# Input stage: key/value weight centring on the tensor engine, chunk bounds, last-tile load; finish stage: output stores moved to another queue

A Trainium2 kernel in raw Bass, reviewed for correctness before it was run.

## The reference

~~~python
import numpy as np
import jax
import jax.numpy as jnp
def _softmax(x, axis=-1):
    return jax.nn.softmax(x, axis=axis)
def _gelu(x):
    return jax.nn.gelu(x, approximate=True)
def _silu(x):
    return jax.nn.silu(x)
def _sigmoid(x):
    return jax.nn.sigmoid(x)
def _layernorm(x, axis=-1, eps=1e-05):
    m = jnp.mean(x, axis=axis, keepdims=True)
    v = jnp.var(x, axis=axis, keepdims=True)
    return (x - m) / jnp.sqrt(v + eps)
def _scatter_add(tgt, idx, src, axis=0):
    return tgt.at[idx].add(src)
def _segment_sum(src, seg, n):
    return jax.ops.segment_sum(src, seg, n)
kernel_name = 'mk_gps_d1_gnn_r8_e88e23'
def setup_inputs(seed: int=0):
    np.random.seed(seed)
    _w = jnp.asarray
    def _rec_inputs():
        import jax
        import jax.numpy as jnp
        _gk = jax.random.key(seed)
        x = -0.0003713 + 1 * jax.random.normal(jax.random.fold_in(_gk, 1), (6250, 256), jnp.float32)
        src = jax.random.randint(jax.random.fold_in(_gk, 2), (100000,), 0, 6250, jnp.int32)
        dst = jax.random.randint(jax.random.fold_in(_gk, 3), (100000,), 0, 6250, jnp.int32)
        _o = jnp.argsort(dst, stable=True)
        src = src[_o]
        dst = dst[_o]
        return (x, src, dst)
    x, src, dst = _rec_inputs()
    def _L0_gnn_setup():
        import jax, jax.numpy as jnp
        import numpy as np
        N, E = (6250, 100000)
        NFEAT, NHID, NCLASS, HEADS = (256, 256, 64, 4)
        NEG_SLOPE = 0.2
        def gat_conv(x, src, dst, W, a_src, a_dst, b):
            H, C = a_src.shape
            h = (x @ W).reshape(-1, H, C)
            alpha_s = jnp.einsum('nhc,hc->nh', h, a_src)
            alpha_d = jnp.einsum('nhc,hc->nh', h, a_dst)
            e = jax.nn.leaky_relu(alpha_s[src] + alpha_d[dst], NEG_SLOPE)
            m = jax.ops.segment_max(e, dst, num_segments=N)
            ex = jnp.exp(e - m[dst])
            s = jax.ops.segment_sum(ex, dst, num_segments=N)
            alpha = ex / (s[dst] + 1e-16)
            out = jax.ops.segment_sum(h[src] * alpha[:, :, None], dst, num_segments=N)
            return out.reshape(-1, H * C) + b
        key = jax.random.key(seed)
        ks = jax.random.split(key, 12)
        glorot = lambda k, shape: jax.random.normal(k, shape, jnp.float32) * jnp.sqrt(2.0 / (shape[0] + shape[-1]))
        x = jax.random.normal(ks[0], (N, NFEAT), jnp.float32)
        edge_index = jax.random.randint(ks[1], (2, E), 0, N, jnp.int64)
        W1 = glorot(ks[2], (NFEAT, HEADS * NCLASS))
        att_src1 = glorot(ks[3], (HEADS, NCLASS))
        att_dst1 = glorot(ks[4], (HEADS, NCLASS))
        b1 = jnp.zeros((HEADS * NCLASS,), jnp.float32)
        W2 = glorot(ks[5], (NHID, HEADS * NCLASS))
        att_src2 = glorot(ks[6], (HEADS, NCLASS))
        att_dst2 = glorot(ks[7], (HEADS, NCLASS))
        b2 = jnp.zeros((HEADS * NCLASS,), jnp.float32)
        return {'x': x, 'edge_index': edge_index, 'W1': W1, 'att_src1': att_src1, 'att_dst1': att_dst1, 'b1': b1, 'W2': W2, 'att_src2': att_src2, 'att_dst2': att_dst2, 'b2': b2}
    _L0_gnn_all = _L0_gnn_setup()
    _L0_gnn_in = {k: v for k, v in _L0_gnn_all.items() if k in ('W1', 'att_src1', 'att_dst1', 'b1', 'W2', 'att_src2', 'att_dst2', 'b2')}
    del _L0_gnn_all
    def _L0_mix_setup():
        import jax, jax.numpy as jnp
        import numpy as np
        HEADS = 8
        DIM_HEAD = 64
        EPS = 1e-05
        def _inst_norm_lastdim(t):
            mu = jnp.mean(t, axis=-1, keepdims=True)
            var = jnp.mean(jnp.square(t - mu), axis=-1, keepdims=True)
            return (t - mu) * jax.lax.rsqrt(var + EPS)
        key = jax.random.key(seed)
        k1, k2, k3, k4 = jax.random.split(key, 4)
        b, n, dim = (4, 1024, 256)
        inner = HEADS * DIM_HEAD
        x = jax.random.normal(k1, (b, n, dim), dtype=jnp.float32)
        Wqkv = jax.random.normal(k2, (3 * inner, dim), dtype=jnp.float32) * (1.0 / np.sqrt(dim))
        Wout = jax.random.normal(k3, (dim, inner), dtype=jnp.float32) * (1.0 / np.sqrt(inner))
        bout = jax.random.normal(k4, (dim,), dtype=jnp.float32) * 0.01
        return {'x': x, 'Wqkv': Wqkv, 'Wout': Wout, 'bout': bout}
    _L0_mix_all = _L0_mix_setup()
    _L0_mix_in = {k: v for k, v in _L0_mix_all.items() if k in ('Wqkv', 'Wout', 'bout')}
    del _L0_mix_all
    def _L0_ffn_setup():
        import jax, jax.numpy as jnp
        import numpy as np
        B, S, H, F, E, K = (8, 512, 256, 512, 16, 2)
        EPS = 1e-05
        key = jax.random.key(seed)
        ks = jax.random.split(key, 9)
        sc = 0.02
        return {'x': jax.random.normal(ks[0], (B, S, H), dtype=jnp.float32), 'gate_w': jax.random.normal(ks[1], (H, E), dtype=jnp.float32) * sc, 'gate_b': jnp.zeros((E,), dtype=jnp.float32), 'w1': jax.random.normal(ks[2], (E, H, F), dtype=jnp.float32) * sc, 'b1': jnp.zeros((E, F), dtype=jnp.float32), 'w2': jax.random.normal(ks[3], (E, F, H), dtype=jnp.float32) * sc, 'b2': jnp.zeros((E, H), dtype=jnp.float32), 'gamma': jnp.ones((H,), dtype=jnp.float32), 'beta': jnp.zeros((H,), dtype=jnp.float32)}
    _L0_ffn_all = _L0_ffn_setup()
    _L0_ffn_in = {k: v for k, v in _L0_ffn_all.items() if k in ('gate_w', 'gate_b', 'w1', 'b1', 'w2', 'b2', 'gamma', 'beta')}
    del _L0_ffn_all
    return {'x': x, 'src': src, 'dst': dst, 'L0_gnn_W1': _L0_gnn_in['W1'], 'L0_gnn_att_src1': _L0_gnn_in['att_src1'], 'L0_gnn_att_dst1': _L0_gnn_in['att_dst1'], 'L0_gnn_b1': _L0_gnn_in['b1'], 'L0_gnn_W2': _L0_gnn_in['W2'], 'L0_gnn_att_src2': _L0_gnn_in['att_src2'], 'L0_gnn_att_dst2': _L0_gnn_in['att_dst2'], 'L0_gnn_b2': _L0_gnn_in['b2'], 'L0_mix_Wqkv': _L0_mix_in['Wqkv'], 'L0_mix_Wout': _L0_mix_in['Wout'], 'L0_mix_bout': _L0_mix_in['bout'], 'L0_ffn_gate_w': _L0_ffn_in['gate_w'], 'L0_ffn_gate_b': _L0_ffn_in['gate_b'], 'L0_ffn_w1': _L0_ffn_in['w1'], 'L0_ffn_b1': _L0_ffn_in['b1'], 'L0_ffn_w2': _L0_ffn_in['w2'], 'L0_ffn_b2': _L0_ffn_in['b2'], 'L0_ffn_gamma': _L0_ffn_in['gamma'], 'L0_ffn_beta': _L0_ffn_in['beta']}
def reference(x, src, dst, L0_gnn_W1, L0_gnn_att_src1, L0_gnn_att_dst1, L0_gnn_b1, L0_gnn_W2, L0_gnn_att_src2, L0_gnn_att_dst2, L0_gnn_b2, L0_mix_Wqkv, L0_mix_Wout, L0_mix_bout, L0_ffn_gate_w, L0_ffn_gate_b, L0_ffn_w1, L0_ffn_b1, L0_ffn_w2, L0_ffn_b2, L0_ffn_gamma, L0_ffn_beta):
    import jax
    import jax.numpy as jnp
    def _L0_gnn_ref(x, edge_index, W1, att_src1, att_dst1, b1, W2, att_src2, att_dst2, b2):
        import jax, jax.numpy as jnp
        import numpy as np
        N, E = (6250, 100000)
        NFEAT, NHID, NCLASS, HEADS = (256, 256, 64, 4)
        NEG_SLOPE = 0.2
        def gat_conv(x, src, dst, W, a_src, a_dst, b):
            H, C = a_src.shape
            h = (x @ W).reshape(-1, H, C)
            alpha_s = jnp.einsum('nhc,hc->nh', h, a_src)
            alpha_d = jnp.einsum('nhc,hc->nh', h, a_dst)
            e = jax.nn.leaky_relu(alpha_s[src] + alpha_d[dst], NEG_SLOPE)
            m = jax.ops.segment_max(e, dst, num_segments=N)
            ex = jnp.exp(e - m[dst])
            s = jax.ops.segment_sum(ex, dst, num_segments=N)
            alpha = ex / (s[dst] + 1e-16)
            out = jax.ops.segment_sum(h[src] * alpha[:, :, None], dst, num_segments=N)
            return out.reshape(-1, H * C) + b
        loops = jnp.arange(N, dtype=edge_index.dtype)
        src = jnp.concatenate([edge_index[0], loops])
        dst = jnp.concatenate([edge_index[1], loops])
        x0 = jax.nn.relu(gat_conv(x, src, dst, W1, att_src1, att_dst1, b1))
        x2 = gat_conv(x0, src, dst, W2, att_src2, att_dst2, b2)
        return x2
    def _L0_mix_ref(x, Wqkv, Wout, bout):
        import jax, jax.numpy as jnp
        import numpy as np
        HEADS = 8
        DIM_HEAD = 64
        EPS = 1e-05
        def _inst_norm_lastdim(t):
            mu = jnp.mean(t, axis=-1, keepdims=True)
            var = jnp.mean(jnp.square(t - mu), axis=-1, keepdims=True)
            return (t - mu) * jax.lax.rsqrt(var + EPS)
        b, n, dim = x.shape
        qkv = jnp.einsum('bnc,fc->bnf', x, Wqkv)
        q, k, v = jnp.split(qkv, 3, axis=-1)
        def to_heads(t):
            return t.reshape(b, n, HEADS, DIM_HEAD).transpose(0, 2, 1, 3)
        q, k, v = (to_heads(q), to_heads(k), to_heads(v))
        k = _inst_norm_lastdim(k)
        v = _inst_norm_lastdim(v)
        dots = jnp.einsum('bhnd,bhne->bhde', k, v)
        out = jnp.einsum('bhnd,bhde->bhne', q, dots) / n
        out = out.transpose(0, 2, 1, 3).reshape(b, n, HEADS * DIM_HEAD)
        return jnp.einsum('bnf,cf->bnc', out, Wout) + bout
    def _L0_ffn_ref(x, gate_w, gate_b, w1, b1, w2, b2, gamma, beta):
        import jax, jax.numpy as jnp
        import numpy as np
        B, S, H, F, E, K = (8, 512, 256, 512, 16, 2)
        EPS = 1e-05
        gate_logits = x @ gate_w + gate_b
        topk_vals, topk_idx = jax.lax.top_k(gate_logits, K)
        topk_w = jax.nn.softmax(topk_vals, axis=-1)
        h = jax.nn.relu(jnp.einsum('bsh,ehf->bsef', x, w1) + b1)
        expert_out = jnp.einsum('bsef,efh->bseh', h, w2) + b2
        sel = jnp.take_along_axis(expert_out, topk_idx[:, :, :, None], axis=2)
        moe = jnp.sum(topk_w[..., None] * sel, axis=2)
        y = x + moe
        mu = jnp.mean(y, axis=-1, keepdims=True)
        var = jnp.var(y, axis=-1, keepdims=True)
        return (y - mu) / jnp.sqrt(var + EPS) * gamma + beta
    edge_index = jnp.stack([src, dst])
    xn = _layernorm(x, axis=-1)
    x = x + _L0_gnn_ref(xn, edge_index, L0_gnn_W1, L0_gnn_att_src1, L0_gnn_att_dst1, L0_gnn_b1, L0_gnn_W2, L0_gnn_att_src2, L0_gnn_att_dst2, L0_gnn_b2) + _L0_mix_ref(xn[None], L0_mix_Wqkv, L0_mix_Wout, L0_mix_bout)[0]
    x = x + _L0_ffn_ref(_layernorm(x, axis=-1)[None], L0_ffn_gate_w, L0_ffn_gate_b, L0_ffn_w1, L0_ffn_b1, L0_ffn_w2, L0_ffn_b2, L0_ffn_gamma, L0_ffn_beta)[0]
    return x
_drawn_inputs = setup_inputs
def setup_inputs(seed=0):
    import zlib
    import numpy as np
    out = dict(_drawn_inputs(seed))
    spreads = {'L0_gnn_b1': (0.0, 0.1),
     'L0_gnn_b2': (0.0, 0.1),
     'L0_ffn_gate_b': (0.0, 0.1),
     'L0_ffn_b1': (0.0, 0.757),
     'L0_ffn_b2': (0.0, 0.1),
     'L0_ffn_gamma': (1.0, 0.2),
     'L0_ffn_beta': (0.0, 0.1)}
    factors = {'L0_gnn_att_dst1': 3.846,
     'L0_gnn_att_src2': 3.878,
     'L0_gnn_att_dst2': 8.0,
     'L0_mix_bout': 6.023}
    for name, (base, spread) in spreads.items():
        noise = np.random.default_rng([zlib.crc32(name.encode()), seed]).standard_normal(out[name].shape)
        drawn = base * np.exp(spread * noise) if base else spread * noise
        out[name] = jnp.asarray(drawn.astype(out[name].dtype))
    for name, factor in factors.items():
        out[name] = (out[name] * factor).astype(out[name].dtype)
    return out
~~~

## The kernel before

This version passed the check below.

Parts that the change does not touch are left out, as marked.

~~~python
from contextlib import ExitStack
import numpy as np
import concourse.bass as bass
from concourse import mybir
F32 = mybir.dt.float32
BF16 = mybir.dt.bfloat16
I32 = mybir.dt.int32
I16 = mybir.dt.int16
U32 = mybir.dt.uint32
ALU = mybir.AluOpType
ACT = mybir.ActivationFunctionType
AX = mybir.AxisListType
ds = bass.ds
P = 128
N = 6250
E = 100000
C = 256
H = 4
CH = C // H
NT = (N + P - 1) // P
LAST = N - (NT - 1) * P
KT = 8
CE = KT * P
SLOTS = 3
NC = -(-E // CE)
FULL = E // CE
REST = (E - FULL * CE) // KT
GW = C + H
HW = C + 2 * H
MH = 8
MD = 64
MI = MH * MD
EPS = 1e-5
SLOPE = 0.2
FAR = 60.0
BIG = 3e38
SPREAD = 1024.0
NX = 16
FF = 512
A2 = 2 * N
XT = (A2 + NX * (P - 1)) // P
LEAD = (2, 1)
assert (E - FULL * CE) % KT == 0 and REST < P
def hold(eng, sem, value, tick):
    eng.wait_ge(sem, value)
    eng.sem_inc(tick, 1)
class Chain:
    def __init__(self, eng, sem):
        self.eng, self.sem, self.base, self.n = eng, sem, 0, 0
    def link(self, ins):
        self.n += 1
        ins.then_inc(self.sem, 1)
        self.eng.wait_ge(self.sem, self.base + self.n)
    def hold(self, ins, tick):
        self.n += 1
        ins.then_inc(self.sem, 1)
        hold(self.eng, self.sem, self.base + self.n, tick)
    def at(self, base):
        self.base, self.n = base, 0
def rows_of(i):
    return LAST if isinstance(i, int) and i == NT - 1 else P
def skewed(eng, n, period, head, tail, stages):
# ... lines 63 to 79 left out
BUFS = 4
# ... lines 81 to 88 left out
def build(nc, a, out):
    dram = {}
    def scratch(name, shape, dt=F32):
        dram[name] = nc.dram_tensor(name, shape, dt, kind="Internal").ap()
# ... lines 93 to 100 left out
    weights_in = nc.alloc_semaphore(name="weights_in")
    firsts = [{n: nc.alloc_semaphore(name=f"ahead{l}_{n}") for n in ("idx_in0", "idx_in1", "idx_in2", *[f"g_in{q}" for q in range(LEAD[l])])} for l in range(2)]
    with ExitStack() as top:
        def sb(name, shape, dt=F32, ctx=top):
            return ctx.enter_context(nc.sbuf_tensor(name, shape, dt))
        def stage(program, *args):
            own = []
            def sem(name):
                own.append(nc.alloc_semaphore(name=name))
# ... lines 110 to 125 left out
        with ExitStack() as gnn:
# ... lines 127 to 158 left out
            with ExitStack() as edge:
                G = sb("gathered", [P, SLOTS, KT, GW], F32, edge)
# ... lines 161 to 176 left out
def bound_values(dve, chain, s, ps, ident, acc, dtab, own, peak, parts, wide, places):
# ... lines 178 to 182 left out
    chain.link(dve.tensor_tensor(ends[0:LAST, 0:H], ends[0:LAST, 0:H], acc[0:LAST, NT - 1, C:GW], ALU.max))
    dve.tensor_scalar(ends[:, H:2 * H], low[:], -1.0, None, ALU.mult).then_inc(s["ends"], 1)
    dve.wait_ge(s["bounds_turned"], 1)
    chain.link(dve.tensor_reduce(head[:], ps[0:2 * H, 0:P], AX.X, ALU.max))
    dve.tensor_scalar(diag[:], ident[0:2 * H, 0:2 * H], head[:, 0:1], None, ALU.mult).then_inc(s["diagonal"], 1)
    chain.link(dve.tensor_tensor(own[:], acc[:, 0:NT + 2, C:GW], dtab[:, 0:NT + 2, :], ALU.add))
    dve.scalar_tensor_tensor(own[:], own[:], SLOPE, own[:], ALU.mult, ALU.max)
    split(chain, parts, dtab[:, 0:NT + 2, :], rest, 0)
    dve.wait_ge(s["bounds_spread"], 1)
    chain.link(dve.tensor_copy(ends_all[:], ps[:, 256:256 + 2 * H]))
    chain.link(dve.tensor_tensor(spread[:], ends_all[:, 0:H], ends_all[:, H:2 * H], ALU.add))
# ... lines 194 to 202 left out
def inputs(nc, a, srcp, codes_d, xnT_d, table, partition, ident, identb, ones, iota, eps, code, lower, upper, first_tile, passes,
           acc, dtab, dotsT, wext, attention_weights, spaces, idx, G, ahead, own, peak, parts, wide, sem):
    with ExitStack() as ctx:
        def sb(name, shape, dt=F32):
            return ctx.enter_context(nc.sbuf_tensor(name, shape, dt))
        def pb(name, shape):
            return ctx.enter_context(nc.psum_tensor(name, shape, F32))
        iota_i = sb("iota_i", [P, P], I32)
        partition_i = sb("partition_i", [P, 1], I32)
        zero_i = sb("zero_i", [P, KT], I32)
        free, late = spaces
        flat = free[:].rearrange("p e a f -> p e (a f)")
        by_chunk_i, rel_c, residue_c = (flat[0:NC, e].bitcast(I32) for e in range(3))
        low, high, code_f = (flat[0:NC, e] for e in range(3, 6))
        code_c = sb("code_c", [NC, CE], I16)
        ends = sb("ends", [P, 2])
        rows = sb("rows", [1, 2 * P])
        rows_i = sb("rows_i", [1, P], I32)
        start_i = sb("start_i", [1, P], I32)
        spread_row = sb("spread_row", [1, NC])
        span = sb("span", [1, P])
        due = sb("due", [1, P])
        due_i = sb("due_i", [1, P], I32)
        least = sb("least", [1, 1])
        count = sb("count", [1, 1])
        count_i = sb("count_i", [1, 1], I32)
        base = sb("base", [P, NC])
        wkvT, wq, woutT, wext1 = attention_weights
        att = sb("att0", [P, 2, C])
        attw = sb("attw0", [P, 2, C])
        att1 = sb("att1", [P, 2, C])
        wkv = late[:, 0:2].rearrange("p e a f -> p (e a f)").rearrange("p (k c) -> p k c", c=C)
        wmean = sb("wmean", [P, 2 * MH])
        wout = late[:, 2]
        x = late[:, 3].rearrange("p a f -> p (a f)").rearrange("p (k c) -> p k c", c=C)
        st = sb("st", [P, 2, 6])
        mv = sb("mv", [P, 2, 2])
        rs = sb("rs", [P, 2, 2])
        xn = sb("xn", [P, 2, C])
        xnT = late[:, 4].rearrange("p a f -> p (a f)").rearrange("p (b k f) -> p b k f", b=BUFS, k=2)
        psX = pb("psX", [P, 2, 512])
        psH = pb("psH", [P, 2, 512])
        psE = pb("psE", [P, 512])
        psC = pb("psC", [P, 2, 512])
        places = bound_places(sb)
        s = {n: sem("i_" + n) for n in ("x_in0", "x_in1", "x_in2", "x_in3", "xT_out0", "xT_out1", "xT_out2", "xT_out3", "xT_ps", "xT", "h_ps", "h_out",
                                        "h_stored", "stats", "root", "xn", "first", "norm", "tick",
                                        "filled", "dst_in", "src_stored", "codes_stored", "consts", "steps", "turned", "rowed", "spread", "tiled", "zeroed",
                                        "coded", "spread_codes", "codes_turned", "codes_moved",
                                        "bounds_steps", "ends", "bounds_turned", "diagonal", "bounds_spread", "w0_in", "w1_in", "w_mix_in", "w_steps", "w_columns", "w_turned", "w_moved")}
        block = ctx.enter_context(nc.Block())
        @block.sync
        def _(sp):
            def load(i, q):
                r = rows_of(i)
                if later(i, BUFS):
                    sp.wait_ge(s["xn"], i - BUFS + 1)
                sp.dma_start(x[0:r, q, :], a["x"][ds(i * P, r), :]).then_inc(s[f"x_in{q}"], 16)
            def store_x(i, q):
                sp.wait_ge(s["xT"], i + 1)
                sp.dma_start(xnT_d[ds(i, 1), :, :].rearrange("o p f -> (o p) f"), xnT[:, q, :, :].rearrange("p k f -> p (k f)")).then_inc(s[f"xT_out{q}"], 16)
            tiles(sp, (0, load), (4, store_x))
            sp.wait_ge(s["src_stored"], 32)
            for q in range(SLOTS):
                sp.dma_start(idx[:, q, :], srcp[q * CE:(q + 1) * CE].rearrange("(p t) -> p t", t=KT)).then_inc(ahead[f"idx_in{q}"], 16)
            sp.wait_ge(s["coded"], 1)
            sp.dma_start(codes_d.rearrange("(c e) -> c e", e=CE), code_c[:]).then_inc(s["codes_stored"], 16)
            for q in range(BUFS):
                sp.wait_ge(s[f"xT_out{q}"], 16 * uses(q))
            sp.wait_ge(s["codes_stored"], 16)
        @block.gpsimd
        def _(pool):
# ... lines 275 to 282 left out
            pool.wait_ge(s["filled"], 2)
            pool.dma_start(by_chunk_i[0:FULL, :], a["dst"][0:FULL * CE].rearrange("(k e) -> k e", e=CE)).then_inc(s["dst_in"], 16)
            pool.dma_start(by_chunk_i[FULL:NC, 0:REST * KT], a["dst"][FULL * CE:E].rearrange("(k e) -> k e", k=1)).then_inc(s["dst_in"], 16)
            pool.dma_start(srcp[E:NC * CE].rearrange("(p t) -> p t", t=KT), zero_i[0:P - REST, :]).then_inc(s["src_stored"], 16)
            pool.dma_start(srcp[0:E].rearrange("(p f) -> p f", p=P // 4), a["src"].rearrange("(p f) -> p f", p=P // 4)).then_inc(s["src_stored"], 16)
            pool.dma_start(wkv[:], a["L0_mix_Wqkv"][MI:3 * MI, :].rearrange("(k p) c -> p k c", p=P)).then_inc(s["w_mix_in"], 16)
            pool.dma_start(wout[:], a["L0_mix_Wout"].rearrange("(k p) c -> p k c", p=P)).then_inc(s["w_mix_in"], 16)
            pool.dma_start(wq, a["L0_mix_Wqkv"][0:MI, :].rearrange("(k p) c -> p k c", p=P)).then_inc(s["w_mix_in"], 16)
            pool.dma_start(wext1[:, :, 0:C], a["L0_gnn_W2"].rearrange("(k p) n -> p k n", p=P)).then_inc(s["w1_in"], 16)
            pool.dma_start(att1[:, 0, :], a["L0_gnn_att_src2"].rearrange("(o h) c -> o (h c)", o=1).to_broadcast([P, C])).then_inc(s["w1_in"], 16)
            pool.dma_start(att1[:, 1, :], a["L0_gnn_att_dst2"].rearrange("(o h) c -> o (h c)", o=1).to_broadcast([P, C])).then_inc(s["w1_in"], 16)
            def store_h(i, q):
                pool.wait_ge(s["h_out"], i * 2 + 2)
# ... lines 296 to 304 left out
        def _(dve):
            chain, first, norm = Chain(dve, s["steps"]), Chain(dve, s["first"]), Chain(dve, s["norm"])
            weights = Chain(dve, s["w_steps"])
            dve.memset(zero_i[:], 0).then_inc(s["filled"], 1)
            dve.memset(by_chunk_i[:], 1 << 20).then_inc(s["filled"], 1)
            dve.memset(acc[:, NT:NT + 2, :], 0.0)
            dve.memset(acc[:, NT + 2, :], 1.0)
            dve.memset(dtab[:, NT:NT + 3, :], 0.0)
            dve.memset(dotsT[:], 0.0)
            dve.memset(ends[:], 0.0)
            dve.wait_ge(s["consts"], 1)
            dve.tensor_copy(iota[:], iota_i[:])
            dve.tensor_copy(partition[:], partition_i[:])
            dve.tensor_copy(identb[:], ident[:])
            dve.wait_ge(s["w0_in"], 48)
            attention_columns(dve, weights, wext, att, attw)
            dve.sem_inc(s["w_columns"], 1)
            def stats(i, q):
                first.at(i)
                dve.wait_ge(s[f"x_in{q}"], (i - q) * 16 // BUFS + 16)
                first.hold(dve.bn_stats(st[:, q % 2, :], x[:, q, :]), s["tick"])
                dve.bn_aggr(mv[:, q % 2, :], st[:, q % 2, :]).then_inc(s["stats"], 1)
            def normalise(i, q):
                norm.at(i)
                dve.wait_ge(s["root"], i + 1)
                norm.link(dve.reciprocal(rs[:, q % 2, 1:2], rs[:, q % 2, 0:1]))
                if later(i, 2):
                    dve.wait_ge(s["xT_ps"], i - 1)
                dve.tensor_scalar(xn[:, q % 2, :], x[:, q, :], mv[:, q % 2, 0:1], rs[:, q % 2, 1:2], ALU.subtract, ALU.mult).then_inc(s["xn"], 1)
            tiles(dve, (2, normalise), (0, stats))
            dve.wait_ge(s["dst_in"], 32)
            chain.link(dve.tensor_copy(low[:], by_chunk_i[:]))
            chain.link(dve.tensor_scalar(high[:], low[:], float(1 << 19), -float(1 << 20), ALU.is_ge, ALU.mult))
            chain.link(dve.tensor_tensor(high[:], high[:], low[:], ALU.add))
            chain.link(dve.tensor_reduce(ends[0:NC, 0:1], low[:], AX.X, ALU.min))
            dve.tensor_reduce(ends[0:NC, 1:2], high[:], AX.X, ALU.max).then_inc(s["tiled"], 1)
            chain.link(dve.tensor_scalar(rel_c[:], low[:], ends[0:NC, 0:1], None, ALU.subtract))
            chain.link(dve.tensor_scalar(residue_c[:], by_chunk_i[:], P - 1, None, ALU.bitwise_and))
            chain.link(dve.tensor_scalar(rel_c[:], rel_c[:], 7, None, ALU.arith_shift_right))
            dve.wait_ge(s["tiled"], 1)
            dve.tensor_copy(high[:], residue_c[:])
            chain.link(dve.tensor_copy(low[:], rel_c[:]))
            dve.scalar_tensor_tensor(code_f[:], low[:], SPREAD, high[:], ALU.mult, ALU.add).then_inc(s["spread_codes"], 1)
            chain.link(dve.scalar_tensor_tensor(low[:], low[:], float(P), high[:], ALU.mult, ALU.add))
            dve.tensor_scalar(code_c[:].rearrange("c (k p) -> c p k", k=KT), low[:].rearrange("c (p k) -> c p k", k=KT), float(1 << 14), None, ALU.min).then_inc(s["coded"], 1)
            dve.wait_ge(s["turned"], 1)
            chain.link(dve.tensor_copy(rows[:], psE[0:1, 0:2 * P]))
            chain.link(dve.tensor_copy(rows_i[:], rows[:, 0:P]))
# ... lines 353 to 360 left out
            chain.link(dve.tensor_scalar(due_i[:], due_i[:], 1, None, ALU.arith_shift_right))
            chain.link(dve.tensor_scalar(due_i[:], due_i[:], P, None, ALU.mult))
            chain.link(dve.tensor_copy(due[:], due_i[:]))
            chain.link(dve.tensor_tensor(due[:, 0:NC], rows[:, 0:NC], due[:, 0:NC], ALU.subtract))
            chain.link(dve.tensor_reduce(least[:], due[:, 1:NC], AX.X, ALU.min))
            chain.link(dve.tensor_scalar(least[:], least[:], 0.0, None, ALU.is_lt))
            chain.link(dve.tensor_copy(count[:], count_i[:]))
            chain.link(dve.scalar_tensor_tensor(least[:], count[:], 0.0, least[:], ALU.is_gt, ALU.max))
            chain.link(dve.tensor_scalar(least[:], least[:], 1.0, None, ALU.add))
            dve.tensor_tensor(passes[:], count[:], least[:], ALU.add)
            dve.wait_ge(s["w1_in"], 48)
            attention_columns(dve, weights, wext1, att1, attw)
            dve.wait_ge(s["w_moved"], 6)
            for kc in range(2):
                w = wkvT[:, kc, :, :].rearrange("p a (g d) -> p (a g) d", d=MD)
                weights.link(dve.tensor_reduce(wmean[:], w, AX.X, ALU.add))
                weights.link(dve.tensor_scalar(wmean[:], wmean[:], 1.0 / MD, None, ALU.mult))
                weights.link(dve.tensor_tensor(w, w, wmean[:].rearrange("p (g d) -> p g d", d=1).to_broadcast([P, 2 * MH, MD]), ALU.subtract))
            dve.wait_ge(s["spread"], 1)
            chain.link(dve.tensor_copy(base[:], psE[:, 2 * P:2 * P + NC]))
            dve.tensor_scalar(lower[:], base[:], partition[:, 0:1], None, ALU.is_le)
            dve.tensor_scalar(upper[:], base[:], partition[:, 0:1], None, ALU.is_gt)
            dve.wait_ge(s["h_out"], 2 * NT)
            bound_values(dve, Chain(dve, s["bounds_steps"]), s, psH[:, 0], ident, acc, dtab, own, peak, parts, wide, places)
        @block.scalar
        def _(act):
            act.dma_start(wext[:, :, 0:C], a["L0_gnn_W1"].rearrange("(k p) n -> p k n", p=P)).then_inc(s["w0_in"], 16)
            act.dma_start(att[:, 0, :], a["L0_gnn_att_src1"].rearrange("(o h) c -> o (h c)", o=1).to_broadcast([P, C])).then_inc(s["w0_in"], 16)
            act.dma_start(att[:, 1, :], a["L0_gnn_att_dst1"].rearrange("(o h) c -> o (h c)", o=1).to_broadcast([P, C])).then_inc(s["w0_in"], 16)
            act.wait_ge(s["consts"], 1)
            def project(i, q):
# ... lines 392 to 397 left out
            def turned(i, q):
                act.wait_ge(s["xT_ps"], i + 1)
                if later(i, BUFS):
                    act.wait_ge(s[f"xT_out{q}"], (i - q) * 16 // BUFS)
                act.activation(xnT[:, q, :, :].rearrange("p k f -> p (k f)"), psX[:, q % 2, 0:2 * P], ACT.Copy).then_inc(s["xT"], 1)
            tiles(act, (0, root), (2, turned), (3, project))
            for g in range(6):
                act.wait_ge(s["w_turned"], g + 1)
                if g < 4:
                    kc, q = g // 2, g % 2
                    act.activation(wkvT[:, kc, q, :], psX[:, g % 2, :], ACT.Copy).then_inc(s["w_moved"], 1)
                else:
                    act.activation(woutT[:, :, (g - 4) * P:(g - 3) * P], psX[:, g % 2, :].rearrange("p (k f) -> p k f", k=4), ACT.Copy).then_inc(s["w_moved"], 1)
            act.wait_ge(s["codes_turned"], 1)
            for b in range(2):
# ... lines 413 to 415 left out
        def _(pe):
# ... lines 417 to 422 left out
                ins.then_inc(s["h_ps"], 1)
            def turn(i, q):
                pe.wait_ge(s["xn"], i + 1)
                if later(i, 2):
                    pe.wait_ge(s["xT"], i - 1)
                for kc in range(2):
                    ins = pe.transpose(psX[:, q % 2, kc * P:(kc + 1) * P], xn[:, q % 2, kc * P:(kc + 1) * P], ident[:])
                ins.then_inc(s["xT_ps"], 1)
            pe.wait_ge(s["consts"], 1)
            pe.wait_ge(s["w_columns"], 1)
            tiles(pe, (2, turn), (3, project))
            pe.wait_ge(s["w_mix_in"], 48)
            pe.wait_ge(s["xT"], NT)
            for g in range(6):
                if g > 1:
                    pe.wait_ge(s["w_moved"], g - 1)
                for j in range(4):
                    if g < 4:
                        kc, q = g // 2, g % 2
                        ins = pe.transpose(psX[:, g % 2, j * P:(j + 1) * P], wkv[:, 4 * q + j, kc * P:(kc + 1) * P], ident[:])
                    else:
                        ins = pe.transpose(psX[:, g % 2, j * P:(j + 1) * P], wout[:, g - 4, j * P:(j + 1) * P], ident[:])
                ins.then_inc(s["w_turned"], 1)
            pe.wait_ge(s["tiled"], 1)
            pe.transpose(psE[0:1, 0:P], ends[:, 0:1], ident[:])
            pe.transpose(psE[0:1, P:2 * P], ends[:, 1:2], ident[:]).then_inc(s["turned"], 1)
            pe.wait_ge(s["spread_codes"], 1)
            for t in range(KT):
                ins = pe.transpose(psC[:, t // 4, t % 4 * NC:(t % 4 + 1) * NC], code_f[:].rearrange("c (p t) -> c t p", t=KT)[:, t], ident[0:NC, 0:NC])
            ins.then_inc(s["codes_turned"], 1)
            pe.wait_ge(s["rowed"], 1)
            pe.matmul(psE[:, 2 * P:2 * P + NC], ones[0:1, :], spread_row[:], start=True, stop=True).then_inc(s["spread"], 1)
            pe.wait_ge(s["ends"], 1)
            pe.transpose(psH[0:2 * H, 0, 0:P], places[1][:], ident[:]).then_inc(s["bounds_turned"], 1)
            pe.wait_ge(s["diagonal"], 1)
            pe.matmul(psH[:, 0, 256:256 + 2 * H], ones[0:2 * H, :], places[3][:], start=True, stop=True).then_inc(s["bounds_spread"], 1)
def attention_columns(dve, chain, wext, att, attw):
    for j in range(2):
# ... lines 461 to 469 left out
def bounds(nc, layer, ident, ones, acc, dtab, own, peak, parts, wide, table, idx, G, ahead, mixing, sem):
    with ExitStack() as ctx:
        def sb(name, shape, dt=F32):
            return ctx.enter_context(nc.sbuf_tensor(f"{name}_{layer}", shape, dt))
        places = bound_places(sb)
        ends, diag = places[1], places[3]
        ps = ctx.enter_context(nc.psum_tensor(f"bd_ps{layer}", [P, 512], F32))
        if mixing:
            dotsT, woutT, wq, zmix, mixM = mixing
            psZ = ctx.enter_context(nc.psum_tensor("bd_psZ", [P, 2, 512], F32))
            psM = ctx.enter_context(nc.psum_tensor("bd_psM", [P, 512], F32))
# ... lines 481 to 505 left out
        def _(pe):
            if mixing:
                for hp in range(4):
                    ins = pe.matmul(psZ[:, hp // 2, (hp % 2) * C:(hp % 2 + 1) * C], dotsT[:, hp, :], woutT[:, hp, :], start=True, stop=True)
                ins.then_inc(s["values_mixed"], 1)
            pe.wait_ge(s["ends"], 1)
            pe.transpose(ps[0:2 * H, 0:P], ends[:], ident[:]).then_inc(s["bounds_turned"], 1)
            pe.wait_ge(s["diagonal"], 1)
            pe.matmul(ps[:, 256:256 + 2 * H], ones[0:2 * H, :], diag[:], start=True, stop=True).then_inc(s["bounds_spread"], 1)
            if mixing:
                pe.wait_ge(s["zmix"], 1)
# ... lines 517 to 523 left out
def maxima(nc, layer, srcp, table, ident, identb, iota, own, peak, parts, wide, windows, sem):
    with ExitStack() as ctx:
        def sb(name, shape, dt=F32):
            return ctx.enter_context(nc.sbuf_tensor(f"{name}_{layer}", shape, dt))
        def pb(name, shape, dt=F32):
            return ctx.enter_context(nc.psum_tensor(f"{name}_{layer}", shape, dt))
# ... lines 530 to 535 left out
        G = sb("mx_gathered", [P, KT, GW])
# ... lines 537 to 563 left out
        def _(sp):
            def step(g, c):
                sp.wait_ge(s["read"], g + 1)
                sp.dma_start(idx[:], srcp[ds(c * CE, CE)].rearrange("(p t) -> p t", t=KT)).then_inc(s["idx_in"], 16)
            with far(sp):
                passes_over(sp, lambda r: None, step)
# ... lines 570 to 579 left out
        def _(dve):
            chain = Chain(dve, s["steps"])
            STEPS = 10
# ... lines 583 to 652 left out
def gat_edges(nc, layer, srcp, table, idx, G, ahead, codes_d, partition, iota, acc, own, peak, parts, windows, attention, last, sem):
    with ExitStack() as ctx:
        def sb(name, shape, dt=F32):
            return ctx.enter_context(nc.sbuf_tensor(f"{name}_{layer}", shape, dt))
        def pb(name, shape, dt=F32):
            return ctx.enter_context(nc.psum_tensor(f"{name}_{layer}", shape, dt))
# ... lines 659 to 732 left out
        PER_STORE = 16 if attention else 32
# ... lines 734 to 764 left out
        def _(sp):
            def next_load(r):
                for c in range(NC, NC + SLOTS):
                    q = c % SLOTS
                    hold(sp, s["logits"], r * NC + c + 1, s["tick"])
                    sp.dma_start(idx[:, q, :], srcp[q * CE:(q + 1) * CE].rearrange("(p t) -> p t", t=KT)).then_inc(s[f"idx_in{q}"], 16)
            def load(g, c, q, par, use):
                if isinstance(c, int) and c < SLOTS:
                    return
                hold(sp, s["logits"], g + 1, s["tick"])
                sp.dma_start(idx[:, q, :], srcp[ds(c * CE, CE)].rearrange("(p t) -> p t", t=KT)).then_inc(s[f"idx_in{q}"], 16)
            def load_codes(g, c, q, par, use):
                hold(sp, s["hotT"], g + 1, s["tick"])
                sp.dma_start(codes[:, par, :], codes_d[ds(c * CE, CE)].rearrange("(o e) -> o e", o=1).to_broadcast([P, CE])).then_inc(s[f"codes_in{par}"], 16)
            sp.sem_inc(s["stored"], PER_STORE)
            if attention:
# ... lines 781 to 787 left out
            else:
                def load_x(t, i, b, use):
                    n = rows_of(i)
                    sp.wait_ge(s["mixed"], t + 1)
                    sp.dma_start(x[b][0:n, :], a["x"][ds(i * P, n), :]).then_inc(s[f"x_in{b}"], 16)
                    sp.dma_start(xnT[b], xnT_d[ds(i, 1), :, :].rearrange("o p f -> (o p) f")).then_inc(s[f"x_in{b}"], 16)
                rounds = chunks(sp, new_pass(sp), next_load, (0, load), (-1, load_codes), (6, load_x, True), head=SLOTS)
            for q in range(SLOTS):
# ... lines 796 to 798 left out
        def _(pool):
            steps = Chain(pool, s["dest_steps"])
            def dests():
                pool.tensor_scalar(dest[:], iota[0:1, 0:NT], behind[:, 0:1], float(NT + 2), ALU.add, ALU.min).then_inc(s["dests"], 1)
            def gather_rows(q):
                for k in range(KT):
# ... lines 805 to 829 left out
        def _(dve):
# ... lines 831 to 834 left out
            dve.sem_inc(s["hotT"], 2)
            dve.tensor_tensor(own[:], own[:], peak[:], ALU.subtract).then_inc(s["own"], 1)
            for q in range(SLOTS):
                dve.tensor_copy(psA[:, q, 512 - P:512], iota[:]).then_inc(s["columns"], 1)
# ... lines 839 to 845 left out
            STEPS = 1
# ... lines 847 to 854 left out
            def edge_logits(g, c, q, par, use):
                logit.at(g * 2)
                dve.wait_ge(s["targets"], g + 1)
                dve.tensor_reduce(both[:], psD.rearrange("p k c h -> p k h c"), AX.X, ALU.add).then_inc(s["target_read"], 1)
                dve.wait_ge(s["target_read"], g + 2)
                dve.wait_ge(s[f"g_in{q}"], 16 * KT * use + 16 * KT)
                logit.link(dve.tensor_tensor(z[:], target, G[:, q, :, C:GW], ALU.add))
                logit.link(dve.scalar_tensor_tensor(z[:], z[:], SLOPE, z[:], ALU.mult, ALU.max))
                dve.tensor_tensor(t[:], z[:], maximum, ALU.subtract).then_inc(s["logits"], 1)
            def placed(g, c, q, par, use):
                dve.wait_ge(s["added"], g + 1)
                dve.tensor_tensor(hotf[:, q, :, :], psA[:, q, 512 - P:512].rearrange("p (k f) -> p k f", k=1).to_broadcast([P, KT, P]),
                                  code_r[:, ds(c * KT, KT)].rearrange("p (k f) -> p k f", f=1).to_broadcast([P, KT, P]), ALU.is_equal).then_inc(s["hotf"], 1)
            def edge_scale(g, c, q, par, use):
                dve.wait_ge(s["weights"], g * 2 + 2)
                f = G[:, q, :, 0:C].rearrange("p k (h c) -> p k h c", h=H)
                w = psW[:, 0:KT * H].rearrange("p (k h c) -> p k h c", k=KT, c=1).to_broadcast([P, KT, H, CH])
# ... lines 872 to 1059 left out
        def _(pe):
# ... lines 1061 to 1129 left out
            else:
                def mix(t, i, b, use):
                    pe.wait_ge(s[f"x_in{b}"], 32 * use + 32)
                    pe.wait_ge(s["hidden"], t + 2)
                    pe.wait_ge(s["xf"], t + 1)
# ... lines 1135 to 1139 left out
                    pe.matmul(psY[:, 0:C], ones[0:1, :], total_bias, start=False, stop=False)
                    pe.matmul(psY[:, 0:C], ident[:], hidden, start=False, stop=True).then_inc(s["mixed"], 1)
                def fin_turn(t, i, b, use):
                    pe.wait_ge(s["xf"], t + 2)
# ... lines 1144 to 1157 left out
def order(nc, a, xf_d, ident, ones, hot, extra, token, expert_f, expert, landed, acc, w1, w1e, w2, b1T, weights_in, sem):
    with ExitStack() as ctx:
        def sb(name, shape, dt=F32):
            return ctx.enter_context(nc.sbuf_tensor(name, shape, dt))
        GROUP = 3
# ... lines 1163 to 1191 left out
        ps = [ctx.enter_context(nc.psum_tensor(f"ops{n}", [P, 512], F32)) for n in range(4)]
        psL = ctx.enter_context(nc.psum_tensor("opsL", [P, 512], F32))
        psB = ctx.enter_context(nc.psum_tensor("opsB", [P, 512], F32))
        psE = ctx.enter_context(nc.psum_tensor("opsE", [P, 512], F32))
# ... lines 1196 to 1198 left out
        HALF = (NT + 1) // 2
# ... lines 1200 to 1226 left out
        def _(dve):
# ... lines 1228 to 1265 left out
            for g, group in enumerate(groups):
# ... lines 1267 to 1269 left out
                for into, width, at, told in ((places, XT, tile, "places"), (slots, P, slot, "slots")):
                    dve.tensor_tensor(into[:, g % 2, 0:n, :], across[:, 0:width].rearrange("p (m f) -> p m f", m=1).to_broadcast([P, n, width]),
                                      at[:, lo:hi, :].rearrange("p t (k f) -> p (t k) f", f=1).to_broadcast([P, n, width]), ALU.is_equal).then_inc(s[told], 1)
                if g == 2:
                    dve.wait_ge(s["column"], 1)
                    chain.link(dve.tensor_copy(columns[:], psE[0:NX, 0:P + 1:P]))
                    dve.tensor_scalar(past[:], across[0:NX, 0:XT], columns[:, 0:1], None, ALU.is_ge).then_inc(s["past"], 1)
                    chain.link(dve.scalar_tensor_tensor(idle, across[0:1, 0:XT], upto[0:1, NX - 1:NX], across[0:1, 0:XT], ALU.is_ge, ALU.mult))
            dve.wait_ge(s["owner"], 1)
# ... lines 1279 to 1290 left out
        def _(pe):
# ... lines 1292 to 1304 left out
            for g, group in enumerate(groups):
# ... lines 1306 to 1313 left out
                if g == 3:
                    pe.wait_ge(s["past"], 1)
                    pe.matmul(psE[:, 2 * P:2 * P + XT], ones[0:NX, :], past[:], start=True, stop=True)
                    pe.matmul(psE[0:1, 3 * P:3 * P + XT], columns[:, 1:2], past[:], start=True, stop=True).then_inc(s["owner"], 1)
def experts(nc, a, xf_d, moe_d, spare_d, ident, expert, expert_f, token, landed, w1, w1e, w2, b1T, acc, weights_in, sem):
    with ExitStack() as ctx:
        def sb(name, shape, dt=F32):
            return ctx.enter_context(nc.sbuf_tensor(name, shape, dt))
        def pb(name):
            return ctx.enter_context(nc.psum_tensor(name, [P, 2, 512], F32))
# ... lines 1324 to 1342 left out
        def _(sp):
            def bias(j, q):
                e = expert_of(sp, j)
                if later(j, 2):
                    sp.wait_ge(s["o"], j - 1)
                sp.dma_start(b2[:, q % 2, :], a["L0_ffn_b2"][ds(e, 1), :].to_broadcast([P, C])).then_inc(s[f"b2_{q % 2}"], 16)
            pairs(sp, (0, bias))
        @block.scalar
        def _(act):
            def turned(j, q):
                act.wait_ge(s["turned"], j + 1)
                if later(j, 2):
                    act.wait_ge(s["hid_ps"], j - 1)
                act.activation(xT[:, q % 2, :, :].rearrange("p k f -> p (k f)"), psX[:, q % 2, 0:2 * P], ACT.Copy).then_inc(s["xT"], 1)
            def weights(j, q):
                e = expert_of(act, j)
                if later(j, 2):
# ... lines 1360 to 1369 left out
        def _(dve):
# ... lines 1371 to 1376 left out
            def relu(j, q):
# ... lines 1378 to 1381 left out
                for k in range(FF // P):
                    dve.tensor_scalar(hidT[:, q % 2, k * P:(k + 1) * P], psH[:, q % 2, k * P:(k + 1) * P],
                                      b1T[:, ds(e, 1), k:k + 1].rearrange("p o k -> p (o k)"), 0.0, ALU.add, ALU.max).then_inc(s["hidT"], 1)
            def number(j, q):
                if later(j, BUFS):
# ... lines 1387 to 1430 left out
        def _(pool):
# ... lines 1432 to 1446 left out
            for b in range(2):
                pool.wait_ge(s[f"summed{b}"], 16 * len(range(b, XT, 2)) + 16)
def finish(nc, a, moe_d, out, eps, ident, acc, sem):
    with ExitStack() as ctx:
        def sb(name, shape, dt=F32):
            return ctx.enter_context(nc.sbuf_tensor(name, shape, dt))
        DEEP = 8
# ... lines 1454 to 1461 left out
        ps = ctx.enter_context(nc.psum_tensor("fps", [P, BUFS, 512], F32))
        s = {n: sem("f_" + n) for n in ("loaded", "halves", "stats", "root", "reciprocal", "centred", "inverse", "summed", "o", "tick")}
        s.update({f"{n}{q}": sem(f"f_{n}{q}") for n in ("moe", "out") for q in range(DEEP)})
        block = ctx.enter_context(nc.Block())
        def told(step):
            return lambda i, q, u: step(i, q)
        def deep(eng, *stages):
            skewed(eng, NT, DEEP, DEEP, 1, [(o, told(step)) for o, step in stages])
        @block.sync
        def _(sp):
            sp.dma_start(gamma[:], a["L0_ffn_gamma"].rearrange("(o e) -> o e", o=1).to_broadcast([P, C])).then_inc(s["loaded"], 16)
            def load(i, q):
                if later(i, DEEP):
                    sp.wait_ge(s["centred"], i - DEEP + 1)
                sp.dma_start(moe[:, q, :], moe_d[ds(i * P, P), :]).then_inc(s[f"moe{q}"], 16)
            deep(sp, (0, load))
        @block.gpsimd
        def _(pool):
            def store(i, q):
                r = rows_of(i)
                pool.wait_ge(s["o"], i + 1)
                pool.dma_start(out[ds(i * P, r), :], o[0:r, q, :]).then_inc(s[f"out{q}"], 16)
            deep(pool, (0, store))
            for q in range(DEEP):
                pool.wait_ge(s[f"out{q}"], 16 * len(range(q, NT, DEEP)))
        @block.scalar
        def _(act):
            def root(i, q):
                act.wait_ge(s["stats"], i + 1)
                act.activation(rs[:, q % BUFS, 0:1], mv[:, q % BUFS, 1:2], ACT.Sqrt, bias=eps[:, 0:1]).then_inc(s["root"], 1)
            def copy(i, q):
                act.wait_ge(s["summed"], i + 1)
                if later(i, DEEP):
                    act.wait_ge(s[f"out{q}"], (i - q) * 2)
                act.activation(o[:, q, :], ps[:, q % BUFS, 0:C], ACT.Copy).then_inc(s["o"], 1)
            def invert(i, q):
                act.wait_ge(s["reciprocal"], i + 1)
# ... lines 1499 to 1503 left out
        def _(dve):
# ... lines 1505 to 1513 left out
            def centre(i, q):
                dve.wait_ge(s["stats"], i + 1)
                if later(i, BUFS):
                    dve.wait_ge(s["summed"], i - BUFS + 1)
                dve.scalar_tensor_tensor(centred[:, q % BUFS, :], moe[:, q, :], mv[:, q % BUFS, 0:1], gamma[:], ALU.subtract, ALU.mult).then_inc(s["centred"], 1)
            def invert(i, q):
                dve.wait_ge(s["root"], i + 1)
# ... lines 1521 to 1526 left out
        def _(pe):
            def total(i, q):
# ... lines 1529 to 1532 left out
                pe.wait_ge(s["inverse"], i + 1)
                pe.matmul(ps[:, q % BUFS, 0:C], inverse[:, q % BUFS, :], centred[:, q % BUFS, :], start=False, stop=True).then_inc(s["summed"], 1)
            deep(pe, (2, total))
_INS = ["x", "src", "dst", "L0_gnn_W1", "L0_gnn_att_src1", "L0_gnn_att_dst1", "L0_gnn_b1", "L0_gnn_W2", "L0_gnn_att_src2",
        "L0_gnn_att_dst2", "L0_gnn_b2", "L0_mix_Wqkv", "L0_mix_Wout", "L0_mix_bout", "L0_ffn_gate_w", "L0_ffn_gate_b",
        "L0_ffn_w1", "L0_ffn_b1", "L0_ffn_w2", "L0_ffn_b2", "L0_ffn_gamma", "L0_ffn_beta"]
def kernel(**inputs):
# ... lines 1540 to 1545 left out
    for name in _INS:
        array = _np.ascontiguousarray(inputs[name])
        arrays[f"in_{name}"] = array
        args[name] = nc.dram_tensor(f"in_{name}", array.shape, _mybir.dt.from_np(array.dtype), kind="ExternalInput").ap()
    out = nc.dram_tensor("out_0", (N, C), _mybir.dt.float32, kind="ExternalOutput").ap()
# ... lines 1551 to 1554 left out
~~~

## The change

The change takes work off the vector engine and the Pool queue. The per-head mean of the key and value weights is removed by multiplying with a block matrix I − 1/64 while the weights are turned. The largest destination of each chunk comes from two partial maxima, so the padding needs no masking. The 106-row last tile is loaded as 96 + 10 rows to use more DMA engines, and the final output is stored from the sync queue, six tiles behind the loads.

~~~diff
--- before.py
+++ after.py
@@ -39,8 +39,9 @@
 FF = 512
 A2 = 2 * N
 XT = (A2 + NX * (P - 1)) // P
 LEAD = (2, 1)
+EVEN = LAST // 16 * 16
 assert (E - FULL * CE) % KT == 0 and REST < P
 def hold(eng, sem, value, tick):
     eng.wait_ge(sem, value)
     eng.sem_inc(tick, 1)
@@ -215,8 +216,10 @@
         by_chunk_i, rel_c, residue_c = (flat[0:NC, e].bitcast(I32) for e in range(3))
         low, high, code_f = (flat[0:NC, e] for e in range(3, 6))
         code_c = sb("code_c", [NC, CE], I16)
         ends = sb("ends", [P, 2])
+        behind_most = sb("behind_most", [FULL, 1])
+        centring = sb("centring", [P, P])
         rows = sb("rows", [1, 2 * P])
         rows_i = sb("rows_i", [1, P], I32)
         start_i = sb("start_i", [1, P], I32)
         spread_row = sb("spread_row", [1, NC])
@@ -231,9 +234,8 @@
         att = sb("att0", [P, 2, C])
         attw = sb("attw0", [P, 2, C])
         att1 = sb("att1", [P, 2, C])
         wkv = late[:, 0:2].rearrange("p e a f -> p (e a f)").rearrange("p (k c) -> p k c", c=C)
-        wmean = sb("wmean", [P, 2 * MH])
         wout = late[:, 2]
         x = late[:, 3].rearrange("p a f -> p (a f)").rearrange("p (k c) -> p k c", c=C)
         st = sb("st", [P, 2, 6])
         mv = sb("mv", [P, 2, 2])
@@ -248,16 +250,20 @@
         s = {n: sem("i_" + n) for n in ("x_in0", "x_in1", "x_in2", "x_in3", "xT_out0", "xT_out1", "xT_out2", "xT_out3", "xT_ps", "xT", "h_ps", "h_out",
                                         "h_stored", "stats", "root", "xn", "first", "norm", "tick",
                                         "filled", "dst_in", "src_stored", "codes_stored", "consts", "steps", "turned", "rowed", "spread", "tiled", "zeroed",
                                         "coded", "spread_codes", "codes_turned", "codes_moved",
-                                        "bounds_steps", "ends", "bounds_turned", "diagonal", "bounds_spread", "w0_in", "w1_in", "w_mix_in", "w_steps", "w_columns", "w_turned", "w_moved")}
+                                        "centring", "bounds_steps", "ends", "bounds_turned", "diagonal", "bounds_spread", "w0_in", "w1_in", "w_mix_in", "w_steps", "w_columns", "w_turned", "w_moved")}
         block = ctx.enter_context(nc.Block())
         @block.sync
         def _(sp):
             def load(i, q):
                 r = rows_of(i)
                 if later(i, BUFS):
                     sp.wait_ge(s["xn"], i - BUFS + 1)
+                if r < P:
+                    sp.dma_start(x[0:EVEN, q, :], a["x"][i * P:i * P + EVEN, :]).then_inc(s[f"x_in{q}"], 16)
+                    sp.dma_start(x[EVEN:r, q, :], a["x"][i * P + EVEN:N, :]).then_inc(s[f"x_in{q}"], 16)
+                    return
                 sp.dma_start(x[0:r, q, :], a["x"][ds(i * P, r), :]).then_inc(s[f"x_in{q}"], 16)
             def store_x(i, q):
                 sp.wait_ge(s["xT"], i + 1)
                 sp.dma_start(xnT_d[ds(i, 1), :, :].rearrange("o p f -> (o p) f"), xnT[:, q, :, :].rearrange("p k f -> p (k f)")).then_inc(s[f"xT_out{q}"], 16)
@@ -315,14 +321,17 @@
             dve.wait_ge(s["consts"], 1)
             dve.tensor_copy(iota[:], iota_i[:])
             dve.tensor_copy(partition[:], partition_i[:])
             dve.tensor_copy(identb[:], ident[:])
+            for b in range(P // MD):
+                dve.tensor_scalar(centring[:, b * MD:(b + 1) * MD], ident[:, b * MD:(b + 1) * MD], 1.0, None, ALU.mult)
+                dve.tensor_scalar(centring[b * MD:(b + 1) * MD, b * MD:(b + 1) * MD], ident[b * MD:(b + 1) * MD, b * MD:(b + 1) * MD], -1.0 / MD, None, ALU.add).then_inc(s["centring"], 1)
             dve.wait_ge(s["w0_in"], 48)
             attention_columns(dve, weights, wext, att, attw)
             dve.sem_inc(s["w_columns"], 1)
             def stats(i, q):
                 first.at(i)
-                dve.wait_ge(s[f"x_in{q}"], (i - q) * 16 // BUFS + 16)
+                dve.wait_ge(s[f"x_in{q}"], (i - q) * 16 // BUFS + (16 if rows_of(i) == P else 32))
                 first.hold(dve.bn_stats(st[:, q % 2, :], x[:, q, :]), s["tick"])
                 dve.bn_aggr(mv[:, q % 2, :], st[:, q % 2, :]).then_inc(s["stats"], 1)
             def normalise(i, q):
                 norm.at(i)
@@ -333,12 +342,12 @@
                 dve.tensor_scalar(xn[:, q % 2, :], x[:, q, :], mv[:, q % 2, 0:1], rs[:, q % 2, 1:2], ALU.subtract, ALU.mult).then_inc(s["xn"], 1)
             tiles(dve, (2, normalise), (0, stats))
             dve.wait_ge(s["dst_in"], 32)
             chain.link(dve.tensor_copy(low[:], by_chunk_i[:]))
-            chain.link(dve.tensor_scalar(high[:], low[:], float(1 << 19), -float(1 << 20), ALU.is_ge, ALU.mult))
-            chain.link(dve.tensor_tensor(high[:], high[:], low[:], ALU.add))
+            chain.link(dve.tensor_reduce(ends[0:NC, 1:2], low[:, 0:REST * KT], AX.X, ALU.max))
+            chain.link(dve.tensor_reduce(behind_most[:], low[0:FULL, REST * KT:CE], AX.X, ALU.max))
             chain.link(dve.tensor_reduce(ends[0:NC, 0:1], low[:], AX.X, ALU.min))
-            dve.tensor_reduce(ends[0:NC, 1:2], high[:], AX.X, ALU.max).then_inc(s["tiled"], 1)
+            dve.tensor_tensor(ends[0:FULL, 1:2], ends[0:FULL, 1:2], behind_most[:], ALU.max).then_inc(s["tiled"], 1)
             chain.link(dve.tensor_scalar(rel_c[:], low[:], ends[0:NC, 0:1], None, ALU.subtract))
             chain.link(dve.tensor_scalar(residue_c[:], by_chunk_i[:], P - 1, None, ALU.bitwise_and))
             chain.link(dve.tensor_scalar(rel_c[:], rel_c[:], 7, None, ALU.arith_shift_right))
             dve.wait_ge(s["tiled"], 1)
@@ -369,14 +378,8 @@
             chain.link(dve.tensor_scalar(least[:], least[:], 1.0, None, ALU.add))
             dve.tensor_tensor(passes[:], count[:], least[:], ALU.add)
             dve.wait_ge(s["w1_in"], 48)
             attention_columns(dve, weights, wext1, att1, attw)
-            dve.wait_ge(s["w_moved"], 6)
-            for kc in range(2):
-                w = wkvT[:, kc, :, :].rearrange("p a (g d) -> p (a g) d", d=MD)
-                weights.link(dve.tensor_reduce(wmean[:], w, AX.X, ALU.add))
-                weights.link(dve.tensor_scalar(wmean[:], wmean[:], 1.0 / MD, None, ALU.mult))
-                weights.link(dve.tensor_tensor(w, w, wmean[:].rearrange("p (g d) -> p g d", d=1).to_broadcast([P, 2 * MH, MD]), ALU.subtract))
             dve.wait_ge(s["spread"], 1)
             chain.link(dve.tensor_copy(base[:], psE[:, 2 * P:2 * P + NC]))
             dve.tensor_scalar(lower[:], base[:], partition[:, 0:1], None, ALU.is_le)
             dve.tensor_scalar(upper[:], base[:], partition[:, 0:1], None, ALU.is_gt)
@@ -431,16 +434,17 @@
             pe.wait_ge(s["consts"], 1)
             pe.wait_ge(s["w_columns"], 1)
             tiles(pe, (2, turn), (3, project))
             pe.wait_ge(s["w_mix_in"], 48)
+            pe.wait_ge(s["centring"], 2)
             pe.wait_ge(s["xT"], NT)
             for g in range(6):
                 if g > 1:
                     pe.wait_ge(s["w_moved"], g - 1)
                 for j in range(4):
                     if g < 4:
                         kc, q = g // 2, g % 2
-                        ins = pe.transpose(psX[:, g % 2, j * P:(j + 1) * P], wkv[:, 4 * q + j, kc * P:(kc + 1) * P], ident[:])
+                        ins = pe.matmul(psX[:, g % 2, j * P:(j + 1) * P], wkv[:, 4 * q + j, kc * P:(kc + 1) * P], centring[:], start=True, stop=True)
                     else:
                         ins = pe.transpose(psX[:, g % 2, j * P:(j + 1) * P], wout[:, g - 4, j * P:(j + 1) * P], ident[:])
                 ins.then_inc(s["w_turned"], 1)
             pe.wait_ge(s["tiled"], 1)
@@ -1473,18 +1477,15 @@
             def load(i, q):
                 if later(i, DEEP):
                     sp.wait_ge(s["centred"], i - DEEP + 1)
                 sp.dma_start(moe[:, q, :], moe_d[ds(i * P, P), :]).then_inc(s[f"moe{q}"], 16)
-            deep(sp, (0, load))
-        @block.gpsimd
-        def _(pool):
             def store(i, q):
                 r = rows_of(i)
-                pool.wait_ge(s["o"], i + 1)
-                pool.dma_start(out[ds(i * P, r), :], o[0:r, q, :]).then_inc(s[f"out{q}"], 16)
-            deep(pool, (0, store))
+                sp.wait_ge(s["o"], i + 1)
+                sp.dma_start(out[ds(i * P, r), :], o[0:r, q, :]).then_inc(s[f"out{q}"], 16)
+            deep(sp, (0, load), (6, store))
             for q in range(DEEP):
-                pool.wait_ge(s[f"out{q}"], 16 * len(range(q, NT, DEEP)))
+                sp.wait_ge(s[f"out{q}"], 16 * len(range(q, NT, DEEP)))
         @block.scalar
         def _(act):
             def root(i, q):
                 act.wait_ge(s["stats"], i + 1)
~~~

## The check

The check is the build for the chip, then a run in the instruction-level simulator with its race detector on. The run must end, and the outputs must be finite and agree with the reference within bounds. The ways it can end:

A. it passes
B. a data race: two accesses to the same memory (SBUF, PSUM or DRAM) that nothing orders, a PSUM bank conflict among them
C. a semaphore race: a wait that different increments can meet, or an increment or clear that is not ordered with a wait and can change what the wait sees
D. deadlock or hang: instructions wait on each other for ever, whether the build finds the cycle, the simulator stops, or the run times out
E. NaN or inf turns up in an output or on the way
F. wrong values: finite, but they differ from the reference by more than the check allows
G. a read of memory that was never written or still holds another tile's data, or an access out of bounds
H. the build refuses the kernel: no space, an operand or instruction that the hardware rules do not allow, or a check of the builder such as low-precision accumulation
I. the chip stops the program with an error

## The review, before the run

**Centring matrix (least trusted).** For each b, one `tensor_scalar` writes `centring[:, b*MD:(b+1)*MD]` from `ident`. The next rewrites the 64×64 diagonal block with `-1.0 / MD` added. Nothing waits between them, so this is a write after write on one engine.
- The second reads `ident`, not `centring`, so no stale read is possible. Only the order of the two writes matters.
- The Vector queue is in order. The old kernel already had the neighbouring case of a write right after an unwaited read: `code_f` is computed from `low`, then `low` is overwritten.
- A strict detector could still object to the write pair. This is the main risk.
- PE waits `s["centring"], 2`, and two increments exist. The second is on the last write, so the unsignalled writes precede it in order.
- Both column halves cover all 128 partitions, so nothing is left unwritten.

**Centring product.**
- `matmul(psX, wkv chunk, centring)` gives out[c, f'] = Σ_f wkv[f, c]·centring[f, f']. That is the transposed weight minus its mean over a 64-wide head.
- Each 128-row chunk holds exactly two heads, so the blocks line up.
- 63/64 and −1/64 are exact in fp32, and the operands are fp32.
- Four `start=True` products share a bank on disjoint columns. By the Trainium skill's PSUM page a start clears written-bits and not data, and no product accumulates, so the earlier columns survive.
- Reuse of `psX[:, g % 2]` still waits `w_moved >= g - 1`.

**Dropped DVE wait on `w_moved`.**
- DVE no longer touches `wkvT`.
- Its next PSUM reads are `psE`, after `spread`, and `psH`, after `h_out` and the bound semaphores. Neither shares a bank with `psX`.
- `Chain` counts its own links, so removing six needs no constant changed.

**Chunk bounds.**
- FULL = 97, NC = 98, REST = 84, so REST·KT = 672. The last row has 672 valid entries.
- The max over `low[:, 0:672]` covers all 98 rows. `low[0:FULL, 672:1024]` covers the rest of the full rows.
- Both reductions are linked before the final in-place max, which raises `tiled`. PE transposes `ends` only after that.
- Padding of 1<<20 cannot win the minimum.
- `high` is now first written by the later `tensor_copy`, and nothing reads it before.

**Last x tile.**
- LAST = 106 and EVEN = 96. The pieces are rows 0:96 and 96:106, from sources 6144:6240 and 6240:6250, and they are disjoint.
- i = 48 gives q = 0. Semaphore `x_in0` gets 12·16 + 32 = 224, and the wait is 48·16/4 + 32 = 224.
- Both DMAs are issued after `xn >= 45`, which follows the earlier wait at 192, so no increment can satisfy an older wait.
- `rows_of` needs an integer i. `load` already relied on the integer tail of `tiles` at the same offset 0, so `stats` gets it too.

**Finish stores on SP.**
- At step t, SP runs load(t) and then store(t−6). Store k therefore waits for `o >= k + 1` with loads up to k+6 already issued.
- The finish buffers `mv`, `rs`, `centred`, `inverse` and `ps` are four deep, and PE runs at offset 2. Producing tile k should need no load past about k+4. The ACT and DVE offsets are not shown, but this depth bounds them.
- load(t) needs tile t−8 centred, and ACT's copy(i) needs store(i−8), which SP issues at step i−2. No cycle appears.
- The loop holds (49 − 1 − 14) // 8 = 4 trips of eight. Tile 48 is stored at step 54, in the integer tail, with 106 rows.
- The final waits per `out{q}` moved along unchanged. The store does not cast, so the hardware queue may issue it.

**Space and counts.** `centring` adds 512 bytes per partition and `behind_most` a few, while `wmean` frees 64. The input stage has roughly 47 semaphores, plus ten allocated outside it, against the 256 on the core, of which some are reserved. SBUF slack is not visible but the growth is small.

Chances: A 73%, B 10%, C 3%, D 5%, E 1%, F 3%, G 1%, H 4%, I 0%.

Forecast: A.

## The result

The version failed with a data race.

~~~text
RaceCondition: Single-core race (core 0)
WRITE(centring) without proper synchronization with prior op WRITE(centring) which is DVE instruction #11, but this WRITE is only synchronized with DVE instructions through #0.
Prior Instruction I-362 : DVE TensorScalarPtr out=[dt.float32@centring_set:[[128, 128], [1, 64]]] in=[dt.float32@ident_set:[[128, 128], [1, 64]], 1] op0=AluOpType.mult reverse0=False op1=AluOpType.bypass reverse1=False apply_transpose=False is_tensor_scalar_addr=False is_scalar_tensor_tensor=False is_tensor_tensor_scan=False negate_second_output=False 
Current Instruction I-363 : DVE TensorScalarPtr out=[dt.float32@centring_set:[[128, 64], [1, 64]]] in=[dt.float32@ident_set:[[128, 64], [1, 64]], -0.015625] op0=AluOpType.add reverse0=False op1=AluOpType.bypass reverse1=False apply_transpose=False is_tensor_scalar_addr=False is_scalar_tensor_tensor=False is_tensor_tensor_scan=False negate_second_output=False  update:S[i_centring]++1
~~~

## The repair

A later version passed the same check. Against the failing version:

~~~diff
--- before.py
+++ after.py
@@ -316,20 +316,20 @@
             dve.memset(acc[:, NT:NT + 2, :], 0.0)
             dve.memset(acc[:, NT + 2, :], 1.0)
             dve.memset(dtab[:, NT:NT + 3, :], 0.0)
             dve.memset(dotsT[:], 0.0)
             dve.memset(ends[:], 0.0)
             dve.wait_ge(s["consts"], 1)
             dve.tensor_copy(iota[:], iota_i[:])
             dve.tensor_copy(partition[:], partition_i[:])
             dve.tensor_copy(identb[:], ident[:])
+            chain.link(dve.tensor_copy(centring[:], ident[:]))
             for b in range(P // MD):
-                dve.tensor_scalar(centring[:, b * MD:(b + 1) * MD], ident[:, b * MD:(b + 1) * MD], 1.0, None, ALU.mult)
                 dve.tensor_scalar(centring[b * MD:(b + 1) * MD, b * MD:(b + 1) * MD], ident[b * MD:(b + 1) * MD, b * MD:(b + 1) * MD], -1.0 / MD, None, ALU.add).then_inc(s["centring"], 1)
             dve.wait_ge(s["w0_in"], 48)
             attention_columns(dve, weights, wext, att, attw)
             dve.sem_inc(s["w_columns"], 1)
             def stats(i, q):
                 first.at(i)
                 dve.wait_ge(s[f"x_in{q}"], (i - q) * 16 // BUFS + (16 if rows_of(i) == P else 32))
                 first.hold(dve.bn_stats(st[:, q % 2, :], x[:, q, :]), s["tick"])
                 dve.bn_aggr(mv[:, q % 2, :], st[:, q % 2, :]).then_inc(s["stats"], 1)
~~~

## Why

**The fault.** It lies in the new loop that builds `centring`. Each trip issues two Vector instructions:

`dve.tensor_scalar(centring[:, b * MD:(b + 1) * MD], ident[:, b * MD:(b + 1) * MD], 1.0, None, ALU.mult)`

`dve.tensor_scalar(centring[b * MD:(b + 1) * MD, b * MD:(b + 1) * MD], ident[b * MD:(b + 1) * MD, b * MD:(b + 1) * MD], -1.0 / MD, None, ALU.add).then_inc(s["centring"], 1)`

The first writes 128 partitions by 64 columns. The second writes a 64 by 64 block inside that same range, so the two overlap in 4096 elements. The value left there must be the second one.

The first instruction carries no `then_inc`, and no wait stands between the two. In the detector's account, issue order on the Vector engine does not order two writes to the same bytes.

**The message.** Its prior write has the out pattern `[[128, 128], [1, 64]]`, which is the full-height write. Its current write has `[[128, 64], [1, 64]]` and the immediate `-0.015625`, which is −1/64, the diagonal write.

The Vector stream up to that point holds seven memsets (`zero_i`, `by_chunk_i`, two of `acc`, `dtab`, `dotsT`, `ends`) and three copies (`iota`, `partition`, `identb`). If numbering starts at 1 in this block and waits are not counted, #11 is the first write of trip b = 0. The words "only synchronized with DVE instructions through #0" agree with that count. The only earlier Vector wait in the block is `dve.wait_ge(s["consts"], 1)`, and by the message it carries no completion of a Vector instruction.

**The repair.** The working line is `chain.link(dve.tensor_copy(centring[:], ident[:]))`.
- `link` puts an increment of `s["steps"]` on the copy and makes the Vector engine wait for it before going on. The first wait value is 0 + 1.
- The diagonal writes therefore start after the copy has completed.
- The two diagonal blocks, [0:64, 0:64] and [64:128, 64:128], are disjoint, so they need no order between themselves.
- `s["centring"]` still receives two increments, so `pe.wait_ge(s["centring"], 2)` holds as before.
- `Chain` counts its own links, so the later wait values move up by one without an edit.

This is a cure. It adds a wait on the completion of the earlier writer and hides nothing.

Removing the full-height `tensor_scalar` from the loop is part of the same edit, since leaving it in would repeat the unordered write. Using one copy in place of two multiplications by 1.0 changes no value. Linking each full-height write inside the loop should also do, at the price of one more wait (not run).

**What was not at fault.** The repair touches nothing else, and the repaired version passed the check. The weight matmul with `centring`, the two-part bounds, the 96 + 10 row load and the moved output stores all remain in it unchanged.

**What is not settled.** The run stopped at the first race. It therefore does not show what the values would have been, or whether trip b = 1 would have been reported too.

## On a chip

Not settled: the Trainium skill's VectorE page says the flush between Vector operations is no data-visibility fence, but what it measures is stale reads after writes, and nothing shown measures two overlapping writes. By that page's model of held instructions, the diagonal write of b = 1 starts in another quadrant than the write before it and would wait for every earlier Vector instruction, while that of b = 0 would not. If the earlier write did land last there, that block would stay identity and the first head's mean in each 128-row group would not be removed.

## The review in hindsight

The review named the exact pair of writes, called it least trusted and the "main risk", and still gave B 10% and forecast A.

The step that went wrong is "The Vector queue is in order. The old kernel already had the neighbouring case of a write right after an unwaited read". Both statements are true, and the inference from them is what failed. The precedent is real: `code_f` is computed from `low`, and `low` is overwritten next with no wait, in a version that passed. It shows that the check accepted this one write after an unwaited read. The review leaned on it for a write following a write of the same bytes, though it allowed that a strict detector could object, and it cited no passing line of that kind.

The code pointed to the answer before any run. The two output ranges intersect in a 64 by 64 block. The first instruction has no `then_inc`, and nothing between it and the second waits for any Vector instruction. Elsewhere in this block's printed Vector code, where the same bytes are written twice in close succession the first write has a `link`, as with `rel_c` and with the new `ends[0:NC, 1:2]`.

The findings on the parts outside the `centring` loop were not contradicted: the repaired version kept those lines and passed. The remark that the unsignalled writes precede the last signalled one in order was not tested, since the repair removed those writes.

## What to carry to other kernels

When one buffer is built by a full write and then a patch over part of it, treat the two as a write after a write and put a completion wait between them, even on one engine. Before leaning on a precedent in a passing kernel, check that it is the same kind of pair: one unwaited write after a read that passed says nothing about a write after a write. An instruction without an increment whose bytes are written again soon after is a quick sign to look for.
